# Start-up and x-load rework: LoRA folds staged in a spare weight half, x loads shared by two DMA queues, first weight transposes issued earlier

A Trainium2 kernel in raw Bass, reviewed for correctness before it was run.

## The reference

~~~python
import numpy as np
import jax
import jax.numpy as jnp
def _softmax(x, axis=-1):
    return jax.nn.softmax(x, axis=axis)
def _gelu(x):
    return jax.nn.gelu(x, approximate=True)
def _silu(x):
    return jax.nn.silu(x)
def _sigmoid(x):
    return jax.nn.sigmoid(x)
def _layernorm(x, axis=-1, eps=1e-05):
    m = jnp.mean(x, axis=axis, keepdims=True)
    v = jnp.var(x, axis=axis, keepdims=True)
    return (x - m) / jnp.sqrt(v + eps)
def _scatter_add(tgt, idx, src, axis=0):
    return tgt.at[idx].add(src)
def _segment_sum(src, seg, n):
    return jax.ops.segment_sum(src, seg, n)
kernel_name = 'mk_adaln_ffn_d1_seqx_r4_deb638'
def setup_inputs(seed: int=0):
    np.random.seed(seed)
    _w = jnp.asarray
    def _rec_inputs():
        import jax
        import jax.numpy as jnp
        _rk = jax.random.key(seed)
        x = -7.109e-05 + 0.9999 * jax.random.normal(jax.random.fold_in(_rk, 1), (128, 64, 1024), jnp.float32)
        _lenS = 64 - jax.random.randint(jax.random.fold_in(_rk, 7), (128,), 0, max(1, 64 // 4) + 1, jnp.int32)
        _lenS2 = 64 - jax.random.randint(jax.random.fold_in(_rk, 8), (128,), 0, max(1, 64 // 4) + 1, jnp.int32)
        itok_B_0_15 = jax.random.randint(jax.random.fold_in(_rk, 11), (128,), 0, 16, jnp.int32)
        return (x, itok_B_0_15)
    x, itok_B_0_15 = _rec_inputs()
    def _L0_cond_setup():
        import jax, jax.numpy as jnp
        import numpy as np
        MAX_LORAS = 16
        IN, OUT = (1024, 1024)
        B, S = (8, 512)
        key = jax.random.key(seed)
        k1, k2, k3 = jax.random.split(key, 3)
        x = jax.random.normal(k1, (B, S, IN), dtype=jnp.float32)
        adapter_ids = jax.random.randint(k2, (B,), 0, MAX_LORAS)
        weight = jax.random.normal(k3, (MAX_LORAS, OUT, IN), dtype=jnp.float32) * 0.02
        return {'x': x, 'adapter_ids': adapter_ids, 'weight': weight}
    _L0_cond_all = _L0_cond_setup()
    _L0_cond_in = {k: v for k, v in _L0_cond_all.items() if k in ('weight',)}
    del _L0_cond_all
    def _L0_ffn_setup():
        import jax, jax.numpy as jnp
        import numpy as np
        B_, S, D_IN, D_OUT = (4, 512, 1024, 1024)
        N, RANK, ALPHA = (8, 16, 32)
        SCALE = ALPHA / RANK
        key = jax.random.key(seed)
        kx, ka, kb, kw, kbias = jax.random.split(key, 5)
        x = jax.random.normal(kx, (B_, S, D_IN), dtype=jnp.float32)
        lora_A = jax.random.normal(ka, (N, RANK, D_IN), dtype=jnp.float32) * (1.0 / np.sqrt(D_IN))
        lora_B = jax.random.normal(kb, (N, D_OUT, RANK), dtype=jnp.float32) * (1.0 / np.sqrt(RANK))
        W = jax.random.normal(kw, (D_OUT, D_IN), dtype=jnp.float32) * (1.0 / np.sqrt(D_IN))
        bias = jax.random.normal(kbias, (D_OUT,), dtype=jnp.float32) * 0.01
        lora_weights = jnp.full((N,), 1.0 / N, dtype=jnp.float32)
        return {'x': x, 'lora_A': lora_A, 'lora_B': lora_B, 'W': W, 'bias': bias, 'lora_weights': lora_weights}
    _L0_ffn_all = _L0_ffn_setup()
    _L0_ffn_in = {k: v for k, v in _L0_ffn_all.items() if k in ('lora_A', 'lora_B', 'W', 'bias', 'lora_weights')}
    del _L0_ffn_all
    return {'x': x, 'itok_B_0_15': itok_B_0_15, 'L0_cond_weight': _L0_cond_in['weight'], 'L0_ffn_lora_A': _L0_ffn_in['lora_A'], 'L0_ffn_lora_B': _L0_ffn_in['lora_B'], 'L0_ffn_W': _L0_ffn_in['W'], 'L0_ffn_bias': _L0_ffn_in['bias'], 'L0_ffn_lora_weights': _L0_ffn_in['lora_weights']}
def reference(x, itok_B_0_15, L0_cond_weight, L0_ffn_lora_A, L0_ffn_lora_B, L0_ffn_W, L0_ffn_bias, L0_ffn_lora_weights):
    import jax
    import jax.numpy as jnp
    def _L0_cond_ref(x, adapter_ids, weight):
        import jax, jax.numpy as jnp
        import numpy as np
        MAX_LORAS = 16
        IN, OUT = (1024, 1024)
        B, S = (8, 512)
        w = weight[adapter_ids]
        return jnp.einsum('bsi,boi->bso', x, w)
    def _L0_ffn_ref(x, lora_A, lora_B, W, bias, lora_weights):
        import jax, jax.numpy as jnp
        import numpy as np
        B_, S, D_IN, D_OUT = (4, 512, 1024, 1024)
        N, RANK, ALPHA = (8, 16, 32)
        SCALE = ALPHA / RANK
        h = jnp.einsum('bsd,nrd->nbsr', x, lora_A)
        coef = (SCALE * lora_weights)[:, None, None]
        lora_out = jnp.einsum('nbsr,nor->bso', h, lora_B * coef)
        base = jnp.einsum('bsd,od->bso', x, W) + bias
        return base + lora_out
    x = x + _L0_ffn_ref(_L0_cond_ref(x, itok_B_0_15, L0_cond_weight), L0_ffn_lora_A, L0_ffn_lora_B, L0_ffn_W, L0_ffn_bias, L0_ffn_lora_weights)
    return x
_drawn_inputs = setup_inputs
def setup_inputs(seed=0):
    import zlib
    import numpy as np
    out = dict(_drawn_inputs(seed))
    spreads = {'L0_ffn_lora_weights': (0.125, 0.2)}
    factors = {'L0_ffn_bias': 7.464}
    for name, (base, spread) in spreads.items():
        noise = np.random.default_rng([zlib.crc32(name.encode()), seed]).standard_normal(out[name].shape)
        drawn = base * np.exp(spread * noise) if base else spread * noise
        out[name] = jnp.asarray(drawn.astype(out[name].dtype))
    for name, factor in factors.items():
        out[name] = (out[name] * factor).astype(out[name].dtype)
    return out
~~~

## The kernel before

This version passed the check below.

~~~python
import concourse.bass as bass
from concourse import mybir
from concourse.alu_op_type import AluOpType as ALU
from contextlib import ExitStack
def grouped_adaln_ffn_kernel(nc, x, ids, w, lora_a, lora_b, base_w, bias, lora_weights, out):
    f32, f32r, i32 = mybir.dt.float32, mybir.dt.float32r, mybir.dt.int32
    COPY = mybir.ActivationFunctionType.Copy
    AXX = mybir.AxisListType.X
    SAMPLES, TOK, D = x.shape
    EXPERTS = w.shape[0]
    NLORA, RANK, _ = lora_a.shape
    LORA_SCALE = 32 / RANK
    P = 128
    QUADS, BLK = 4, 32
    SEG = D // QUADS
    KT = D // P
    HALF = 512
    SLOTS = (SAMPLES + EXPERTS) // 2
    TILES = SAMPLES // 2
    POS = 2 * SLOTS
    CHUNKS = D // P
    LOADS = CHUNKS // 2
    TURN = 2
    RING = 4
    AHEAD = 3
    FOLDS = D // P
    assert NLORA * RANK == P and 2 * TOK == P and SLOTS % RING == 0 and TILES % RING == 0
    ctx = ExitStack()
    with ctx:
        def sb(name, shape, dt):
            return ctx.enter_context(nc.sbuf_tensor(name, shape, dt))
        def sem(name):
            return ctx.enter_context(nc.semaphore(name))
        weff = nc.dram_tensor("weff", [D, D], f32, kind="Internal").ap()
        y_scr = nc.dram_tensor("y_scr", [POS, QUADS, TOK, SEG], f32, kind="Internal").ap()
        EXPERT_BYTES = KT * D * 4
        base = -(-nc.sbuf_base // 64) * 64
        arena = sb("arena", [P, (4 * EXPERT_BYTES + base - nc.sbuf_base) // 4], f32)
        w_hi = nc.alloc_sbuf_tensor_at("w_hi", [P, 2, KT, D], f32r, offset=base)
        w_lo = nc.alloc_sbuf_tensor_at("w_lo", [P, 2, KT, D], f32r, offset=base + 2 * EXPERT_BYTES)
        spare = base + 3 * EXPERT_BYTES
        a_sb = nc.alloc_sbuf_tensor_at("a_sb", [P, D], f32, offset=spare)
        b_sb = nc.alloc_sbuf_tensor_at("b_sb", [P, FOLDS, NLORA, RANK], f32, offset=spare + 4 * D)
        bt_sb = nc.alloc_sbuf_tensor_at("bt_sb", [P, D], f32, offset=spare + 8 * D)
        w_raw = [sb(f"w_raw{b}", [P, 2 * P // BLK, SEG], f32) for b in range(2)]
        w_turn = [sb(f"w_turn{b}", [P, KT, P], f32) for b in range(TURN)]
        x_raw = [sb(f"x_raw{b}", [P, P // BLK, SEG], f32) for b in range(2)]
        x_turn = [sb(f"x_turn{h}", [P, KT // 2, P], f32) for h in range(2)]
        x_hi = [sb(f"x_hi{b}", [P, KT, P], f32r) for b in range(RING)]
        x_lo = [sb(f"x_lo{b}", [P, KT, P], f32r) for b in range(RING)]
        stage = [sb(f"stage{b}", [P, D], f32) for b in range(2)]
        bias_sb = w_raw[0][:, 0:D // SEG, :].rearrange("p m n -> p (m n)")
        spare_at = [spare + 12 * D]
        def scratch(name, shape, dt):
            n = 4
            for k in shape[1:]:
                n *= k
            at = spare_at[0]
            spare_at[0] += -(-n // 64) * 64
            assert spare_at[0] <= spare + EXPERT_BYTES
            return nc.alloc_sbuf_tensor_at(name, shape, dt, offset=at)
        ids_i = scratch("ids_i", [P, 1], i32)
        ids_f = scratch("ids_f", [P, 1], f32)
        iota_i = scratch("iota_i", [P, POS], i32)
        iota_f = scratch("iota_f", [P, POS], f32)
        chan_i = scratch("chan_i", [P, 1], i32)
        chan_f = scratch("chan_f", [P, 1], f32)
        onehot = scratch("onehot", [P, EXPERTS], f32)
        ones = scratch("ones", [P, P], f32)
        before = scratch("before", [P, P], f32)
        ident = scratch("ident", [P, P], f32)
        counts = scratch("counts", [P, 4, EXPERTS], f32)
        halves_i = scratch("halves_i", [P, EXPERTS], i32)
        scan = scratch("scan", [P, 2, 3, EXPERTS], f32)
        picked = scratch("picked", [P, 4, EXPERTS], f32)
        mine = scratch("mine", [P, 4], f32)
        vals = scratch("vals", [P, 6], f32)
        at_pos = scratch("at_pos", [P, POS], f32)
        at_order = scratch("at_order", [P, SAMPLES], f32)
        at_rank = scratch("at_rank", [P, EXPERTS + 1], f32)
        slot_sample = sb("slot_sample", [1, POS], i32)
        slot_rank = sb("slot_rank", [1, POS], i32)
        slot_opens = sb("slot_opens", [1, POS], i32)
        slot_used = sb("slot_used", [1, POS], i32)
        order_sample = sb("order_sample", [1, SAMPLES], i32)
        order_pos = sb("order_pos", [1, SAMPLES], i32)
        rank_expert = sb("rank_expert", [1, EXPERTS + 1], i32)
        n_ranks = sb("n_ranks", [1, 1], i32)
        coef = sb("coef", [P, 1], f32)
        scaled_coef = sb("scaled_coef", [P, 1], f32)
        ps = [ctx.enter_context(nc.psum_tensor(f"ps{b}", [P, D], f32)) for b in range(RING)]
        ids_loaded = sem("ids_loaded")
        lora_loaded = sem("lora_loaded")
        iotas = sem("iotas")
        routing = sem("routing")
        counted = sem("counted")
        listed = sem("listed")
        tables = sem("tables")
        b_turned = sem("b_turned")
        b_scaled = sem("b_scaled")
        coef_scaled = sem("coef_scaled")
        weff_ready = sem("weff_ready")
        w_loaded = [sem(f"w_loaded{b}") for b in range(2)]
        w_turned = sem("w_turned")
        w_rounded = sem("w_rounded")
        w_ready = sem("w_ready")
        x_loaded = [sem(f"x_loaded{b}") for b in range(2)]
        first_loaded = sem("first_loaded")
        y_loaded = [sem(f"y_loaded{b}") for b in range(2)]
        x_turned = sem("x_turned")
        x_rounded = sem("x_rounded")
        x_ready = sem("x_ready")
        tile_done = sem("tile_done")
        moved = sem("moved")
        stored = [sem(f"stored{b}") for b in range(2)]
        bias_loaded = sem("bias_loaded")
        rest_loaded = [sem(f"rest_loaded{b}") for b in range(2)]
        rest_biased = sem("rest_biased")
        out_added = sem("out_added")
        out_stored = [sem(f"out_stored{b}") for b in range(2)]
        route_steps = []
        block = ctx.enter_context(nc.Block())
        def entry(eng, table, i, top):
            return eng.value_load(table[0:1, bass.ds(i, 1)], min_val=0, max_val=top)
        @block.sync
        def _(sp):
            def load_expert(k, src, loads=range(LOADS)):
                for c in loads:
                    if not (isinstance(k, int) and k == 0 and c < 2):
                        sp.wait_ge(w_turned, k * CHUNKS + 2 * (c - 1))
                    rows = src[2 * c * P:2 * (c + 1) * P, :].rearrange("(m j) n -> j m n", j=BLK)
                    for q in range(QUADS):
                        sp.dma_start(w_raw[c % 2][BLK * q:BLK * (q + 1), :, :],
                                     rows[:, :, q * SEG:(q + 1) * SEG]).then_inc(w_loaded[c % 2], 16)
            def one(tensor, i):
                return tensor[bass.ds(i, 1)].rearrange("a s n -> (a s) n")
            def load_first_x():
                samples = [entry(sp, slot_sample, h, SAMPLES - 1) for h in range(2)]
                for h in range(2):
                    rows = x[bass.ds(samples[h], 1)].rearrange("a (j m) n -> (a j) m n", m=2)
                    for q in range(QUADS):
                        sp.dma_start(x_raw[0][BLK * q:BLK * (q + 1), 2 * h:2 * h + 2, :],
                                     rows[:, :, q * SEG:(q + 1) * SEG]).then_inc(first_loaded, 16)
            def load_y(t, group, u):
                b = (SLOTS + u) % 2
                pos = [entry(sp, order_pos, 2 * t + h, POS - 1) for h in range(2)]
                last = [u + EXPERTS // 2 - (p if isinstance(group, int) else 0) for p in range(2)]
                stores = [sp.snap(group * (32 * RING // 2) + 16 * (FOLDS // 2) + 32 * (last[p] // 2 + 1))
                          for p in range(2)]
                turned = sp.snap(2 * (t + SLOTS) - 2)
                for p in range(2):
                    sp.wait_ge(stored[p], stores[p])
                sp.wait_ge(x_turned, turned)
                for h in range(2):
                    sp.dma_start(x_raw[b][:, 2 * h:2 * h + 2, :].rearrange("p m n -> p (m n)"),
                                 y_scr[bass.ds(pos[h], 1)].rearrange("a q (j m) n -> (a q j) (m n)", m=2)
                                 ).then_inc(y_loaded[b], 16)
            def load_rest(t, b, stores=None):
                samples = [entry(sp, order_sample, 2 * t + h, SAMPLES - 1) for h in range(2)]
                if stores is not None:
                    sp.wait_ge(out_stored[b], stores)
                for h in range(2):
                    sp.dma_start(stage[b][h * TOK:(h + 1) * TOK, :], one(x, samples[h])).then_inc(rest_loaded[b], 16)
            def load_next_expert(slot):
                opens = entry(sp, slot_opens, 2 * slot, 1)
                with sp.If(opens > 0):
                    rank = entry(sp, slot_rank, 2 * slot, EXPERTS - 1)
                    load_rank(rank + 1)
                with sp.Else():
                    sp.nop()
            def load_rank(k):
                e = entry(sp, rank_expert, k, EXPERTS)
                with sp.If(e < EXPERTS):
                    load_expert(k, one(w, entry(sp, rank_expert, k, EXPERTS - 1)))
                with sp.Else():
                    sp.wait_ge(weff_ready, 16)
                    load_expert(k, weff)
                sp.nop()
            sp.dma_start(ids_i[:, :], ids.rearrange("(s a) -> s a", a=1)).then_inc(ids_loaded, 16)
            load_expert(0, w[0], range(0, LOADS // 2))
            sp.wait_ge(tables, 1)
            load_first_x()
            load_expert(0, w[0], range(LOADS // 2, LOADS))
            load_rank(1)
            with sp.Fori(0, SLOTS - AHEAD) as slot:
                load_next_expert(slot)
            for u in range(AHEAD):
                load_y(u, 0, u)
                load_next_expert(SLOTS - AHEAD + u)
            load_y(AHEAD, 0, AHEAD)
            ranks = entry(sp, n_ranks, 0, EXPERTS)
            sp.wait_ge(w_turned, ranks * CHUNKS + CHUNKS)
            sp.dma_start(bias_sb, bias.rearrange("(a n) -> a n", a=1).to_broadcast([P, D])).then_inc(bias_loaded, 16)
            for t in range(2):
                sp.wait_ge(stored[t], 16 * (FOLDS // 2) + 32 * (SLOTS // 2))
                load_rest(t, t)
            def out_step(g, u, last):
                t = g * RING + u
                if not last:
                    load_y(t + RING, g + 1, u)
                if not (last and u + 2 >= RING):
                    load_rest(t + 2, u % 2, g * (32 * RING // 2) + 32 * (u // 2 + 1))
            with sp.Fori(0, TILES // RING - 1) as g:
                for u in range(RING):
                    out_step(g, u, False)
            for u in range(RING):
                out_step(TILES // RING - 1, u, True)
            for b in range(2):
                sp.wait_ge(out_stored[b], 32 * TILES // 2)
        @block.gpsimd
        def _(pool):
            nc.gpsimd.iota(iota_i[:, :], [[1, POS]], base=0, channel_multiplier=0).then_inc(iotas, 1)
            nc.gpsimd.iota(chan_i[:, :], [[0, 1]], base=0, channel_multiplier=1).then_inc(iotas, 1)
            def load_x(n, b):
                samples = [entry(pool, slot_sample, 2 * n + h, SAMPLES - 1) for h in range(2)]
                if not (isinstance(n, int) and n < 2):
                    pool.wait_ge(x_turned, 2 * n - 2)
                for h in range(2):
                    rows = x[bass.ds(samples[h], 1)].rearrange("a (j m) n -> (a j) m n", m=2)
                    for q in range(QUADS):
                        pool.dma_start(x_raw[b][BLK * q:BLK * (q + 1), 2 * h:2 * h + 2, :],
                                       rows[:, :, q * SEG:(q + 1) * SEG]).then_inc(x_loaded[b], 16)
            pool.wait_ge(tables, 1)
            for n in range(1, RING):
                load_x(n, n % 2)
            for p in range(2):
                pool.wait_ge(stored[p], 16 * (FOLDS // 2))
            pool.dma_start(weff, base_w, accum_op=ALU.add, max_dma_last_dim=4 * D).then_inc(weff_ready, 16)
            with pool.Fori(RING // 2, SLOTS // 2) as g:
                for b in range(2):
                    load_x(2 * g + b, b)
            pool.wait_ge(bias_loaded, 16)
            with pool.Fori(0, TILES // 2) as g:
                for b in range(2):
                    pool.wait_ge(rest_loaded[b], g * 32 + 32)
                    nc.gpsimd.tensor_tensor(stage[b][:, :], stage[b][:, :],
                                            bias_sb, ALU.add).then_inc(rest_biased, 1)
        @block.scalar
        def _(act):
            for n in range(NLORA):
                act.dma_start(b_sb[:, :, n, :], lora_b[n].rearrange("(f p) r -> p f r", p=P)).then_inc(lora_loaded, 16)
            act.dma_start(a_sb[:, :], lora_a.rearrange("n r d -> (n r) d")).then_inc(lora_loaded, 16)
            for n in range(NLORA):
                act.dma_start(coef[n * RANK:(n + 1) * RANK, :],
                              lora_weights[n:n + 1].rearrange("(a b) -> a b", a=1).to_broadcast([RANK, 1])
                              ).then_inc(lora_loaded, 16)
            def round_w(k, par, chunks=range(CHUNKS)):
                for c in chunks:
                    act.wait_ge(w_turned, k * CHUNKS + (c + 1))
                    dst = w_hi[:, bass.ds(par, 1), :, c * P:(c + 1) * P].rearrange("p a t m -> p (a t) m")
                    nc.scalar.activation(dst, w_turn[c % TURN][:, :, :], COPY).then_inc(w_rounded, 1)
            def round_x(n, b):
                if not (isinstance(n, int) and n < RING):
                    act.wait_ge(tile_done, n + (FOLDS - RING + 1))
                for h in range(2):
                    act.wait_ge(x_turned, 2 * n + (h + 1))
                    nc.scalar.activation(x_hi[b][:, h * KT // 2:(h + 1) * KT // 2, :],
                                         x_turn[h][:, :, :], COPY).then_inc(x_rounded, 1)
            def round_next_expert(slot):
                opens = entry(act, slot_opens, 2 * slot, 1)
                with act.If(opens > 0):
                    rank = entry(act, slot_rank, 2 * slot, EXPERTS - 1)
                    act.wait_ge(tile_done, slot + FOLDS)
                    round_w(rank + 1, (rank + 1) % 2)
                with act.Else():
                    act.nop()
            def move_y(slot, u, g):
                act.wait_ge(tile_done, slot + (FOLDS + 1))
                act.wait_ge(stored[u % 2], g * (32 * RING // 2) + (16 * (FOLDS // 2) + 32 * (u // 2)))
                nc.scalar.activation(stage[u % 2][:, :], ps[u][:, :], COPY).then_inc(moved, 1)
                act.wait_ge(moved, slot + (FOLDS + 1))
                for h in range(2):
                    act.dma_start(y_scr[bass.ds(2 * slot + h, 1)].rearrange("a q s n -> s (a q) n"),
                                  stage[u % 2][h * TOK:(h + 1) * TOK, :].rearrange("s (q n) -> s q n", q=QUADS)
                                  ).then_inc(stored[u % 2], 16)
            act.wait_ge(lora_loaded, 16 * (2 * NLORA + 1))
            nc.scalar.activation(scaled_coef[:, :], coef[:, :], COPY, scale=LORA_SCALE).then_inc(coef_scaled, 1)
            act.wait_ge(coef_scaled, 1)
            act.wait_ge(b_turned, 1)
            nc.scalar.activation(bt_sb[:, :], ps[3][:, :], COPY, scale=scaled_coef[:, 0:1]).then_inc(b_scaled, 1)
            def move_fold(f):
                act.wait_ge(tile_done, f + 1)
                if f >= 2:
                    act.wait_ge(stored[f % 2], 16 * (f // 2))
                nc.scalar.activation(stage[f % 2][:, :], ps[f % RING][:, :], COPY).then_inc(moved, 1)
                act.wait_ge(moved, f + 1)
                act.dma_start(weff[f * P:(f + 1) * P, :], stage[f % 2][:, :]).then_inc(stored[f % 2], 16)
            for c in range(CHUNKS // 2):
                round_w(0, 0, [c])
                move_fold(2 * c)
                move_fold(2 * c + 1)
            round_x(0, 0)
            round_w(0, 0, range(CHUNKS // 2, CHUNKS))
            act.wait_ge(tile_done, FOLDS)
            act.wait_ge(tables, 1)
            for n in range(1, AHEAD):
                round_x(n, n)
            round_w(1, 1)
            with act.Fori(0, SLOTS // RING) as g:
                for u in range(RING):
                    slot = g * RING + u
                    round_x(slot + AHEAD, (u + AHEAD) % RING)
                    round_next_expert(slot)
                    move_y(slot, u, g)
            def out_step(g, u, last):
                t = g * RING + u
                if not (last and u + AHEAD >= RING):
                    round_x(t + (SLOTS + AHEAD), (u + AHEAD) % RING)
                act.wait_ge(out_added, t + 1)
                for h in range(2):
                    s = entry(act, order_sample, 2 * t + h, SAMPLES - 1)
                    act.dma_start(out[bass.ds(s, 1)].rearrange("a s n -> (a s) n"),
                                  stage[u % 2][h * TOK:(h + 1) * TOK, :]).then_inc(out_stored[u % 2], 16)
            with act.Fori(0, TILES // RING - 1) as g:
                for u in range(RING):
                    out_step(g, u, False)
            for u in range(RING):
                out_step(TILES // RING - 1, u, True)
        @block.vector
        def _(dve):
            step = [0]
            def link(ins):
                step[0] += 1
                ins.then_inc(routing, 1)
                dve.wait_ge(routing, step[0])
            tt, tsc, cp = nc.vector.tensor_tensor, nc.vector.tensor_scalar, nc.vector.tensor_copy
            link(nc.vector.memset(ones[:, :], 1.0))
            dve.wait_ge(iotas, 2)
            link(cp(iota_f[:, :], iota_i[:, :]))
            link(cp(chan_f[:, :], chan_i[:, :]))
            dve.wait_ge(ids_loaded, 16)
            link(cp(ids_f[:, :], ids_i[:, :]))
            link(tsc(before[:, :], iota_f[:, 0:P], chan_f[:, 0:1], None, ALU.is_gt))
            link(tsc(ident[:, :], iota_f[:, 0:P], chan_f[:, 0:1], None, ALU.is_equal))
            link(tsc(onehot[:, :], iota_f[:, 0:EXPERTS], ids_f[:, 0:1], None, ALU.is_equal))
            onehot_step = step[0]
            dve.wait_ge(counted, 1)
            link(cp(counts[:, 2, :], ps[0][:, 0:EXPERTS]))
            link(cp(counts[:, 3, :], ps[0][:, EXPERTS:2 * EXPERTS]))
            link(tsc(counts[:, 1, :], counts[:, 2, :], 0.0, None, ALU.is_gt))
            link(nc.vector.memset(counts[:, 1, 0:1], 1.0))
            link(tsc(halves_i[:, :], counts[:, 2, :], 1.0, None, ALU.add))
            link(tsc(halves_i[:, :], halves_i[:, :], 1, None, ALU.arith_shift_right))
            link(cp(counts[:, 0, :], halves_i[:, :]))
            link(cp(scan[:, 0, :, :], counts[:, 0:3, :]))
            src, d = 0, 1
            while d < EXPERTS:
                link(cp(scan[:, 1 - src, :, 0:d], scan[:, src, :, 0:d]))
                link(tt(scan[:, 1 - src, :, d:], scan[:, src, :, d:], scan[:, src, :, :EXPERTS - d], ALU.add))
                src, d = 1 - src, 2 * d
            link(cp(n_ranks[0:1, :], scan[0:1, src, 1, EXPERTS - 1:EXPERTS]))
            link(tt(counts[:, 0:3, :], scan[:, src, :, :], counts[:, 0:3, :], ALU.subtract))
            for i in range(4):
                link(tt(picked[:, i, :], counts[:, i, :], onehot[:, :], ALU.mult))
            link(nc.vector.reduce_sum(mine[:, :], picked[:, :, :], AXX))
            link(cp(vals[:, 0:1], chan_f[:, :]))
            link(cp(vals[:, 1:2], mine[:, 1:2]))
            link(nc.vector.memset(vals[:, 3:4], 1.0))
            link(tsc(vals[:, 4:5], mine[:, 0:1], 2.0, mine[:, 3:4], ALU.mult, ALU.add))
            order = picked[:, 0, 0:1]
            link(tt(order, mine[:, 2:3], mine[:, 3:4], ALU.add))
            leads = picked[:, 1, 0:1]
            link(tsc(leads, mine[:, 3:4], 0.0, None, ALU.is_equal))
            link(tsc(vals[:, 2:3], mine[:, 1:2], 0.5, leads, ALU.is_gt, ALU.mult))
            link(tsc(vals[:, 5:6], ids_f[:, :], float(-EXPERTS), leads, ALU.add, ALU.mult))
            link(tsc(at_pos[:, :], iota_f[:, 0:POS], vals[:, 4:5], None, ALU.is_equal))
            link(tsc(at_order[:, :], iota_f[:, 0:SAMPLES], order, None, ALU.is_equal))
            link(tsc(at_rank[:, :], iota_f[:, 0:EXPERTS + 1], mine[:, 1:2], None, ALU.is_equal))
            listed_step = step[0]
            dve.wait_ge(listed, 1)
            link(cp(slot_sample[:, :], ps[1][0:1, 0:POS]))
            link(cp(slot_rank[:, :], ps[1][0:1, POS:2 * POS]))
            link(cp(slot_opens[:, :], ps[1][0:1, 2 * POS:3 * POS]))
            link(cp(slot_used[:, :], ps[1][0:1, HALF:HALF + POS]))
            link(cp(order_sample[:, :], ps[1][0:1, HALF + POS:HALF + POS + SAMPLES]))
            link(cp(order_pos[:, :], ps[1][0:1, HALF + POS + SAMPLES:HALF + POS + 2 * SAMPLES]))
            link(tsc(rank_expert[:, :], ps[2][0:1, 0:EXPERTS + 1], float(EXPERTS), None, ALU.add))
            nc.vector.memset(counts[:, 0, 0:1], 0.0).then_inc(tables, 1)
            def turn_w(k, c):
                load, part = c // 2, c % 2
                if part == 0:
                    dve.wait_ge(w_loaded[load % 2], 16 * QUADS * (load // 2 + 1) + k * (16 * QUADS * LOADS // 2))
                if not (isinstance(k, int) and k == 0 and c < TURN):
                    dve.wait_ge(w_ready, k * CHUNKS + (c - TURN + 1))
                nc.vector.transpose(w_turn[c % TURN][:, :, :].rearrange("p t (m j) -> p m t j", j=BLK),
                                    w_raw[load % 2][:, part * P // BLK:(part + 1) * P // BLK, :].rearrange("p m (t i) -> p m t i", i=BLK)
                                    ).then_inc(w_turned, 1)
            def split_w(k, par, c):
                dve.wait_ge(w_rounded, k * CHUNKS + (c + 1))
                part = slice(c * P, (c + 1) * P)
                hi = w_hi[:, bass.ds(par, 1), :, part].rearrange("p a t m -> p (a t) m")
                lo = w_lo[:, bass.ds(par, 1), :, part].rearrange("p a t m -> p (a t) m")
                tt(lo, w_turn[c % TURN][:, :, :], hi, ALU.subtract).then_inc(w_ready, 1)
            def prepare_w(k, par, chunks=range(CHUNKS)):
                for c in chunks:
                    turn_w(k, c)
                    if c != chunks[0]:
                        split_w(k, par, c - 1)
                split_w(k, par, chunks[-1])
            def prepare_x(n, b, raw, load, loaded=x_loaded, loads=2 * QUADS):
                if isinstance(n, int) and n == 0:
                    dve.wait_ge(first_loaded, 16 * loads)
                else:
                    dve.wait_ge(loaded[raw], load * (16 * loads) + 16 * loads)
                for h in range(2):
                    if not (isinstance(n, int) and n == 0):
                        dve.wait_ge(x_ready, 2 * n + (h - 1))
                    ts = slice(h * KT // 2 * BLK, (h + 1) * KT // 2 * BLK)
                    for s in range(2):
                        last = nc.vector.transpose(
                            x_turn[h][:, :, s * TOK:(s + 1) * TOK].rearrange("p t (j m) -> p m t j", m=2),
                            x_raw[raw][:, 2 * s:2 * s + 2, ts].rearrange("p m (t i) -> p m t i", i=BLK))
                    last.then_inc(x_turned, 1)
                for h in range(2):
                    dve.wait_ge(x_rounded, 2 * n + (h + 1))
                    ts = slice(h * KT // 2, (h + 1) * KT // 2)
                    tt(x_lo[b][:, ts, :], x_turn[h][:, :, :], x_hi[b][:, ts, :], ALU.subtract).then_inc(x_ready, 1)
            def prepare_next_expert(slot):
                opens = entry(dve, slot_opens, 2 * slot, 1)
                with dve.If(opens > 0):
                    rank = entry(dve, slot_rank, 2 * slot, EXPERTS - 1)
                    prepare_w(rank + 1, (rank + 1) % 2)
                with dve.Else():
                    dve.nop()
            prepare_w(0, 0, range(0, CHUNKS // 2))
            prepare_x(0, 0, 0, 0)
            prepare_w(0, 0, range(CHUNKS // 2, CHUNKS))
            for n in range(1, AHEAD):
                prepare_x(n, n, n % 2, (n - 1) // 2)
            dve.wait_ge(tile_done, FOLDS)
            prepare_w(1, 1)
            with dve.Fori(0, SLOTS // RING - 1) as g:
                for u in range(RING):
                    slot = g * RING + u
                    v = u + AHEAD
                    prepare_x(slot + AHEAD, v % RING, v % 2, g * (RING // 2) + (v - 1) // 2)
                    prepare_next_expert(slot)
            for u in range(RING):
                slot = SLOTS - RING + u
                n = slot + AHEAD
                if n < SLOTS:
                    prepare_x(n, n % RING, n % 2, (n - 1) // 2)
                else:
                    prepare_x(n, n % RING, n % 2, (n - SLOTS) // 2, y_loaded, 2)
                prepare_next_expert(slot)
            def out_step(g, u, last):
                t = g * RING + u
                v = u + AHEAD
                if not (last and v >= RING):
                    prepare_x(t + (SLOTS + AHEAD), v % RING, v % 2, g * (RING // 2) + v // 2, y_loaded, 2)
                dve.wait_ge(tile_done, t + (FOLDS + SLOTS + 1))
                dve.wait_ge(rest_biased, t + 1)
                tt(stage[u % 2][:, :], ps[u][:, :], stage[u % 2][:, :], ALU.add).then_inc(out_added, 1)
            with dve.Fori(0, TILES // RING - 1) as g:
                for u in range(RING):
                    out_step(g, u, False)
            for u in range(RING):
                out_step(TILES // RING - 1, u, True)
            route_steps[:] = [onehot_step, listed_step]
        @block.tensor
        def _(pe):
            mm = nc.tensor.matmul
            onehot_step, listed_step = route_steps
            pe.wait_ge(routing, onehot_step)
            mm(ps[0][:, 0:EXPERTS], ones[:, :], onehot[:, :], start=True, stop=True)
            mm(ps[0][:, EXPERTS:2 * EXPERTS], before[:, :], onehot[:, :], start=True, stop=True).then_inc(counted, 1)
            pe.wait_ge(routing, listed_step)
            mm(ps[1][0:1, 0:POS], vals[:, 0:1], at_pos[:, :], start=True, stop=True)
            mm(ps[1][0:1, POS:2 * POS], vals[:, 1:2], at_pos[:, :], start=True, stop=True)
            mm(ps[1][0:1, 2 * POS:3 * POS], vals[:, 2:3], at_pos[:, :], start=True, stop=True)
            mm(ps[1][0:1, HALF:HALF + POS], vals[:, 3:4], at_pos[:, :], start=True, stop=True)
            mm(ps[1][0:1, HALF + POS:HALF + POS + SAMPLES], vals[:, 0:1], at_order[:, :], start=True, stop=True)
            mm(ps[1][0:1, HALF + POS + SAMPLES:HALF + POS + 2 * SAMPLES], vals[:, 4:5], at_order[:, :],
               start=True, stop=True)
            mm(ps[2][0:1, 0:EXPERTS + 1], vals[:, 5:6], at_rank[:, :], start=True, stop=True).then_inc(listed, 1)
            pe.wait_ge(lora_loaded, 16 * (2 * NLORA + 1))
            for f in range(FOLDS):
                last = nc.tensor.transpose(ps[3][:, f * P:(f + 1) * P],
                                           b_sb[:, f, :, :].rearrange("p n r -> p (n r)"), ident[:, :])
            last.then_inc(b_turned, 1)
            pe.wait_ge(b_scaled, 1)
            pe.wait_ge(tables, 1)
            for f in range(FOLDS):
                if f >= RING:
                    pe.wait_ge(moved, f - RING + 1)
                for half in range(2):
                    cols = slice(half * HALF, (half + 1) * HALF)
                    last = mm(ps[f % RING][:, cols], bt_sb[:, f * P:(f + 1) * P], a_sb[:, cols],
                              start=True, stop=True)
                last.then_inc(tile_done, 1)
            def products(b, par, ready):
                for half in range(2):
                    pe.wait_ge(w_ready, ready + (half + 1) * CHUNKS // 2)
                    cols = slice(half * HALF, (half + 1) * HALF)
                    for t in range(KT):
                        hi = w_hi[:, bass.ds(par, 1), t, cols].rearrange("p a m -> p (a m)")
                        lo = w_lo[:, bass.ds(par, 1), t, cols].rearrange("p a m -> p (a m)")
                        mm(ps[b][:, cols], x_hi[b][:, t, :], hi, start=t == 0, stop=False)
                        mm(ps[b][:, cols], x_hi[b][:, t, :], lo, start=False, stop=False)
                        last = mm(ps[b][:, cols], x_lo[b][:, t, :], hi, start=False, stop=t == KT - 1)
                last.then_inc(tile_done, 1)
            with pe.Fori(0, SLOTS // RING) as g:
                for u in range(RING):
                    slot = g * RING + u
                    used = entry(pe, slot_used, 2 * slot, 1)
                    pe.wait_ge(x_ready, 2 * slot + 2)
                    pe.wait_ge(moved, slot + (FOLDS - RING + 1))
                    with pe.If(used > 0):
                        rank = entry(pe, slot_rank, 2 * slot, EXPERTS - 1)
                        products(u, rank % 2, rank * CHUNKS)
                    with pe.Else():
                        for half in range(2):
                            last = mm(ps[u][:, half * HALF:(half + 1) * HALF], x_hi[u][:, 0, :],
                                      x_hi[u][:, 0:KT // 2, :], start=True, stop=True)
                        last.then_inc(tile_done, 1)
            ranks = entry(pe, n_ranks, 0, EXPERTS)
            par = pe.snap(ranks % 2)
            ready = pe.snap(ranks * CHUNKS)
            for u in range(RING):
                pe.wait_ge(x_ready, 2 * (SLOTS + u) + 2)
                pe.wait_ge(moved, FOLDS + SLOTS - RING + u + 1)
                products(u, par, ready)
            with pe.Fori(1, TILES // RING) as g:
                for u in range(RING):
                    t = g * RING + u
                    pe.wait_ge(x_ready, 2 * t + (2 * SLOTS + 2))
                    pe.wait_ge(out_added, t - (RING - 1))
                    products(u, par, ready)
_INS = ['x', 'itok_B_0_15', 'L0_cond_weight', 'L0_ffn_lora_A', 'L0_ffn_lora_B', 'L0_ffn_W', 'L0_ffn_bias',
        'L0_ffn_lora_weights']
_OUTS = [((128, 64, 1024), 'float32')]
def kernel(**inputs):
    import numpy as _np
    import concourse.bacc as _bacc
    from concourse import mybir as _mybir
    from concourse.bass_utils import run_bass_kernel_spmd as _run
    nc = _bacc.Bacc("TRN2", target_bir_lowering=False, num_devices=1)
    arrays, args = {}, []
    for name in _INS:
        a = _np.ascontiguousarray(inputs[name])
        arrays[f"in_{name}_dram"] = a
        args.append(nc.dram_tensor(f"in_{name}_dram", a.shape, _mybir.dt.from_np(a.dtype), kind="ExternalInput").ap())
    for i, (shape, dtype) in enumerate(_OUTS):
        dt = _mybir.dt.from_np(_np.dtype(dtype))
        args.append(nc.dram_tensor(f"out_{i}_dram", shape, dt, kind="ExternalOutput").ap())
    grouped_adaln_ffn_kernel(nc, *args)
    r = _run(nc, [arrays], core_ids=[0])
    return r.results[0]["out_0_dram"]
~~~

## The change

The change shortens the start-up phase and spreads the x traffic over two queues. The eight LoRA fold blocks are collected in `lora_sb`, which borrows the second half of `w_hi` before any expert uses it, and go to `weff` in two large DMAs. The base weights are then added by eight row-block accumulates. Each x tile is loaded half from the Pool queue and half from the SP queue, and the vector engine transposes the first two weight chunks while the routing lists are still being built.

~~~diff
--- before.py
+++ after.py
@@ -37,8 +37,9 @@
         base = -(-nc.sbuf_base // 64) * 64
         arena = sb("arena", [P, (4 * EXPERT_BYTES + base - nc.sbuf_base) // 4], f32)
         w_hi = nc.alloc_sbuf_tensor_at("w_hi", [P, 2, KT, D], f32r, offset=base)
         w_lo = nc.alloc_sbuf_tensor_at("w_lo", [P, 2, KT, D], f32r, offset=base + 2 * EXPERT_BYTES)
+        lora_sb = nc.alloc_sbuf_tensor_at("lora_sb", [P, FOLDS, D], f32, offset=base + EXPERT_BYTES)
         spare = base + 3 * EXPERT_BYTES
         a_sb = nc.alloc_sbuf_tensor_at("a_sb", [P, D], f32, offset=spare)
         b_sb = nc.alloc_sbuf_tensor_at("b_sb", [P, FOLDS, NLORA, RANK], f32, offset=spare + 4 * D)
         bt_sb = nc.alloc_sbuf_tensor_at("bt_sb", [P, D], f32, offset=spare + 8 * D)
@@ -103,10 +104,9 @@
         w_loaded = [sem(f"w_loaded{b}") for b in range(2)]
         w_turned = sem("w_turned")
         w_rounded = sem("w_rounded")
         w_ready = sem("w_ready")
-        x_loaded = [sem(f"x_loaded{b}") for b in range(2)]
-        first_loaded = sem("first_loaded")
+        x_loaded = [[sem(f"x{h}_loaded{b}") for b in range(2)] for h in range(2)]
         y_loaded = [sem(f"y_loaded{b}") for b in range(2)]
         x_turned = sem("x_turned")
         x_rounded = sem("x_rounded")
         x_ready = sem("x_ready")
@@ -121,8 +121,15 @@
         route_steps = []
         block = ctx.enter_context(nc.Block())
         def entry(eng, table, i, top):
             return eng.value_load(table[0:1, bass.ds(i, 1)], min_val=0, max_val=top)
+        def load_sample(eng, n, b, h, sample):
+            if not (isinstance(n, int) and n < 2):
+                eng.wait_ge(x_turned, 2 * n - 2)
+            rows = x[bass.ds(sample, 1)].rearrange("a (j m) n -> (a j) m n", m=2)
+            for q in range(QUADS):
+                eng.dma_start(x_raw[b][BLK * q:BLK * (q + 1), 2 * h:2 * h + 2, :],
+                              rows[:, :, q * SEG:(q + 1) * SEG]).then_inc(x_loaded[h][b], 16)
         @block.sync
         def _(sp):
             def load_expert(k, src, loads=range(LOADS)):
                 for c in loads:
@@ -133,20 +140,16 @@
                         sp.dma_start(w_raw[c % 2][BLK * q:BLK * (q + 1), :, :],
                                      rows[:, :, q * SEG:(q + 1) * SEG]).then_inc(w_loaded[c % 2], 16)
             def one(tensor, i):
                 return tensor[bass.ds(i, 1)].rearrange("a s n -> (a s) n")
-            def load_first_x():
-                samples = [entry(sp, slot_sample, h, SAMPLES - 1) for h in range(2)]
-                for h in range(2):
-                    rows = x[bass.ds(samples[h], 1)].rearrange("a (j m) n -> (a j) m n", m=2)
-                    for q in range(QUADS):
-                        sp.dma_start(x_raw[0][BLK * q:BLK * (q + 1), 2 * h:2 * h + 2, :],
-                                     rows[:, :, q * SEG:(q + 1) * SEG]).then_inc(first_loaded, 16)
+            def load_second_x(n, b):
+                sample = entry(sp, slot_sample, 2 * n + 1, SAMPLES - 1)
+                load_sample(sp, n, b, 1, sample)
             def load_y(t, group, u):
                 b = (SLOTS + u) % 2
                 pos = [entry(sp, order_pos, 2 * t + h, POS - 1) for h in range(2)]
                 last = [u + EXPERTS // 2 - (p if isinstance(group, int) else 0) for p in range(2)]
-                stores = [sp.snap(group * (32 * RING // 2) + 16 * (FOLDS // 2) + 32 * (last[p] // 2 + 1))
+                stores = [sp.snap(group * (32 * RING // 2) + 16 + 32 * (last[p] // 2 + 1))
                           for p in range(2)]
                 turned = sp.snap(2 * (t + SLOTS) - 2)
                 for p in range(2):
                     sp.wait_ge(stored[p], stores[p])
@@ -172,28 +175,34 @@
                 e = entry(sp, rank_expert, k, EXPERTS)
                 with sp.If(e < EXPERTS):
                     load_expert(k, one(w, entry(sp, rank_expert, k, EXPERTS - 1)))
                 with sp.Else():
-                    sp.wait_ge(weff_ready, 16)
+                    sp.wait_ge(weff_ready, 16 * FOLDS)
                     load_expert(k, weff)
                 sp.nop()
             sp.dma_start(ids_i[:, :], ids.rearrange("(s a) -> s a", a=1)).then_inc(ids_loaded, 16)
             load_expert(0, w[0], range(0, LOADS // 2))
             sp.wait_ge(tables, 1)
-            load_first_x()
+            for n in range(2):
+                load_second_x(n, n)
             load_expert(0, w[0], range(LOADS // 2, LOADS))
+            load_second_x(2, 0)
             load_rank(1)
-            with sp.Fori(0, SLOTS - AHEAD) as slot:
-                load_next_expert(slot)
+            load_second_x(3, 1)
+            with sp.Fori(0, (SLOTS - RING) // 2) as g:
+                for b in range(2):
+                    load_second_x(2 * g + (RING + b), b)
+                    load_next_expert(2 * g + b)
+            load_next_expert(SLOTS - RING)
             for u in range(AHEAD):
                 load_y(u, 0, u)
                 load_next_expert(SLOTS - AHEAD + u)
             load_y(AHEAD, 0, AHEAD)
             ranks = entry(sp, n_ranks, 0, EXPERTS)
             sp.wait_ge(w_turned, ranks * CHUNKS + CHUNKS)
             sp.dma_start(bias_sb, bias.rearrange("(a n) -> a n", a=1).to_broadcast([P, D])).then_inc(bias_loaded, 16)
             for t in range(2):
-                sp.wait_ge(stored[t], 16 * (FOLDS // 2) + 32 * (SLOTS // 2))
+                sp.wait_ge(stored[t], 16 + 32 * (SLOTS // 2))
                 load_rest(t, t)
             def out_step(g, u, last):
                 t = g * RING + u
                 if not last:
@@ -210,26 +219,24 @@
         @block.gpsimd
         def _(pool):
             nc.gpsimd.iota(iota_i[:, :], [[1, POS]], base=0, channel_multiplier=0).then_inc(iotas, 1)
             nc.gpsimd.iota(chan_i[:, :], [[0, 1]], base=0, channel_multiplier=1).then_inc(iotas, 1)
-            def load_x(n, b):
-                samples = [entry(pool, slot_sample, 2 * n + h, SAMPLES - 1) for h in range(2)]
-                if not (isinstance(n, int) and n < 2):
-                    pool.wait_ge(x_turned, 2 * n - 2)
-                for h in range(2):
-                    rows = x[bass.ds(samples[h], 1)].rearrange("a (j m) n -> (a j) m n", m=2)
-                    for q in range(QUADS):
-                        pool.dma_start(x_raw[b][BLK * q:BLK * (q + 1), 2 * h:2 * h + 2, :],
-                                       rows[:, :, q * SEG:(q + 1) * SEG]).then_inc(x_loaded[b], 16)
+            def load_first_x(n, b):
+                sample = entry(pool, slot_sample, 2 * n, SAMPLES - 1)
+                load_sample(pool, n, b, 0, sample)
             pool.wait_ge(tables, 1)
-            for n in range(1, RING):
-                load_x(n, n % 2)
+            for n in range(AHEAD):
+                load_first_x(n, n % 2)
             for p in range(2):
-                pool.wait_ge(stored[p], 16 * (FOLDS // 2))
-            pool.dma_start(weff, base_w, accum_op=ALU.add, max_dma_last_dim=4 * D).then_inc(weff_ready, 16)
+                pool.wait_ge(stored[p], 16)
+            for f in range(FOLDS):
+                rows = slice(f * P, (f + 1) * P)
+                pool.dma_start(weff[rows, :], base_w[rows, :], accum_op=ALU.add,
+                               max_dma_last_dim=4 * D).then_inc(weff_ready, 16)
+            load_first_x(AHEAD, AHEAD % 2)
             with pool.Fori(RING // 2, SLOTS // 2) as g:
                 for b in range(2):
-                    load_x(2 * g + b, b)
+                    load_first_x(2 * g + b, b)
             pool.wait_ge(bias_loaded, 16)
             with pool.Fori(0, TILES // 2) as g:
                 for b in range(2):
                     pool.wait_ge(rest_loaded[b], g * 32 + 32)
@@ -265,9 +272,9 @@
                 with act.Else():
                     act.nop()
             def move_y(slot, u, g):
                 act.wait_ge(tile_done, slot + (FOLDS + 1))
-                act.wait_ge(stored[u % 2], g * (32 * RING // 2) + (16 * (FOLDS // 2) + 32 * (u // 2)))
+                act.wait_ge(stored[u % 2], g * (32 * RING // 2) + (16 + 32 * (u // 2)))
                 nc.scalar.activation(stage[u % 2][:, :], ps[u][:, :], COPY).then_inc(moved, 1)
                 act.wait_ge(moved, slot + (FOLDS + 1))
                 for h in range(2):
                     act.dma_start(y_scr[bass.ds(2 * slot + h, 1)].rearrange("a q s n -> s (a q) n"),
@@ -279,19 +286,27 @@
             act.wait_ge(b_turned, 1)
             nc.scalar.activation(bt_sb[:, :], ps[3][:, :], COPY, scale=scaled_coef[:, 0:1]).then_inc(b_scaled, 1)
             def move_fold(f):
                 act.wait_ge(tile_done, f + 1)
-                if f >= 2:
-                    act.wait_ge(stored[f % 2], 16 * (f // 2))
-                nc.scalar.activation(stage[f % 2][:, :], ps[f % RING][:, :], COPY).then_inc(moved, 1)
-                act.wait_ge(moved, f + 1)
-                act.dma_start(weff[f * P:(f + 1) * P, :], stage[f % 2][:, :]).then_inc(stored[f % 2], 16)
-            for c in range(CHUNKS // 2):
+                nc.scalar.activation(lora_sb[:, f, :], ps[f % RING][:, :], COPY).then_inc(moved, 1)
+                if f % (FOLDS // 2) == FOLDS // 2 - 1:
+                    act.wait_ge(moved, f + 1)
+                    half = f // (FOLDS // 2)
+                    act.dma_start(weff[half * HALF:(half + 1) * HALF, :].rearrange("(f p) n -> p f n", p=P),
+                                  lora_sb[:, half * FOLDS // 2:(half + 1) * FOLDS // 2, :]).then_inc(stored[half], 16)
+            folds = iter(range(FOLDS))
+            for c, n in enumerate((1, 1, 1, 2)):
                 round_w(0, 0, [c])
-                move_fold(2 * c)
-                move_fold(2 * c + 1)
+                for _ in range(n):
+                    move_fold(next(folds))
             round_x(0, 0)
-            round_w(0, 0, range(CHUNKS // 2, CHUNKS))
+            for c in range(CHUNKS // 2, CHUNKS):
+                round_w(0, 0, [c])
+                for f in folds:
+                    move_fold(f)
+                    break
+            for p in range(2):
+                act.wait_ge(stored[p], 16)
             act.wait_ge(tile_done, FOLDS)
             act.wait_ge(tables, 1)
             for n in range(1, AHEAD):
                 round_x(n, n)
@@ -323,8 +338,17 @@
                 step[0] += 1
                 ins.then_inc(routing, 1)
                 dve.wait_ge(routing, step[0])
             tt, tsc, cp = nc.vector.tensor_tensor, nc.vector.tensor_scalar, nc.vector.tensor_copy
+            def turn_w(k, c):
+                load, part = c // 2, c % 2
+                if part == 0:
+                    dve.wait_ge(w_loaded[load % 2], 16 * QUADS * (load // 2 + 1) + k * (16 * QUADS * LOADS // 2))
+                if not (isinstance(k, int) and k == 0 and c < TURN):
+                    dve.wait_ge(w_ready, k * CHUNKS + (c - TURN + 1))
+                nc.vector.transpose(w_turn[c % TURN][:, :, :].rearrange("p t (m j) -> p m t j", j=BLK),
+                                    w_raw[load % 2][:, part * P // BLK:(part + 1) * P // BLK, :].rearrange("p m (t i) -> p m t i", i=BLK)
+                                    ).then_inc(w_turned, 1)
             link(nc.vector.memset(ones[:, :], 1.0))
             dve.wait_ge(iotas, 2)
             link(cp(iota_f[:, :], iota_i[:, :]))
             link(cp(chan_f[:, :], chan_i[:, :]))
@@ -366,8 +390,10 @@
             link(tsc(at_pos[:, :], iota_f[:, 0:POS], vals[:, 4:5], None, ALU.is_equal))
             link(tsc(at_order[:, :], iota_f[:, 0:SAMPLES], order, None, ALU.is_equal))
             link(tsc(at_rank[:, :], iota_f[:, 0:EXPERTS + 1], mine[:, 1:2], None, ALU.is_equal))
             listed_step = step[0]
+            for c in range(TURN):
+                turn_w(0, c)
             dve.wait_ge(listed, 1)
             link(cp(slot_sample[:, :], ps[1][0:1, 0:POS]))
             link(cp(slot_rank[:, :], ps[1][0:1, POS:2 * POS]))
             link(cp(slot_opens[:, :], ps[1][0:1, 2 * POS:3 * POS]))
@@ -375,34 +401,24 @@
             link(cp(order_sample[:, :], ps[1][0:1, HALF + POS:HALF + POS + SAMPLES]))
             link(cp(order_pos[:, :], ps[1][0:1, HALF + POS + SAMPLES:HALF + POS + 2 * SAMPLES]))
             link(tsc(rank_expert[:, :], ps[2][0:1, 0:EXPERTS + 1], float(EXPERTS), None, ALU.add))
             nc.vector.memset(counts[:, 0, 0:1], 0.0).then_inc(tables, 1)
-            def turn_w(k, c):
-                load, part = c // 2, c % 2
-                if part == 0:
-                    dve.wait_ge(w_loaded[load % 2], 16 * QUADS * (load // 2 + 1) + k * (16 * QUADS * LOADS // 2))
-                if not (isinstance(k, int) and k == 0 and c < TURN):
-                    dve.wait_ge(w_ready, k * CHUNKS + (c - TURN + 1))
-                nc.vector.transpose(w_turn[c % TURN][:, :, :].rearrange("p t (m j) -> p m t j", j=BLK),
-                                    w_raw[load % 2][:, part * P // BLK:(part + 1) * P // BLK, :].rearrange("p m (t i) -> p m t i", i=BLK)
-                                    ).then_inc(w_turned, 1)
             def split_w(k, par, c):
                 dve.wait_ge(w_rounded, k * CHUNKS + (c + 1))
                 part = slice(c * P, (c + 1) * P)
                 hi = w_hi[:, bass.ds(par, 1), :, part].rearrange("p a t m -> p (a t) m")
                 lo = w_lo[:, bass.ds(par, 1), :, part].rearrange("p a t m -> p (a t) m")
                 tt(lo, w_turn[c % TURN][:, :, :], hi, ALU.subtract).then_inc(w_ready, 1)
             def prepare_w(k, par, chunks=range(CHUNKS)):
                 for c in chunks:
-                    turn_w(k, c)
+                    if not (isinstance(k, int) and k == 0 and c < TURN):
+                        turn_w(k, c)
                     if c != chunks[0]:
                         split_w(k, par, c - 1)
                 split_w(k, par, chunks[-1])
-            def prepare_x(n, b, raw, load, loaded=x_loaded, loads=2 * QUADS):
-                if isinstance(n, int) and n == 0:
-                    dve.wait_ge(first_loaded, 16 * loads)
-                else:
-                    dve.wait_ge(loaded[raw], load * (16 * loads) + 16 * loads)
+            def prepare_x(n, b, raw, load, loaded=x_loaded, loads=QUADS):
+                for sems in loaded:
+                    dve.wait_ge(sems[raw], load * (16 * loads) + 16 * loads)
                 for h in range(2):
                     if not (isinstance(n, int) and n == 0):
                         dve.wait_ge(x_ready, 2 * n + (h - 1))
                     ts = slice(h * KT // 2 * BLK, (h + 1) * KT // 2 * BLK)
@@ -425,30 +441,31 @@
             prepare_w(0, 0, range(0, CHUNKS // 2))
             prepare_x(0, 0, 0, 0)
             prepare_w(0, 0, range(CHUNKS // 2, CHUNKS))
             for n in range(1, AHEAD):
-                prepare_x(n, n, n % 2, (n - 1) // 2)
-            dve.wait_ge(tile_done, FOLDS)
+                prepare_x(n, n, n % 2, n // 2)
+            for p in range(2):
+                dve.wait_ge(stored[p], 16)
             prepare_w(1, 1)
             with dve.Fori(0, SLOTS // RING - 1) as g:
                 for u in range(RING):
                     slot = g * RING + u
                     v = u + AHEAD
-                    prepare_x(slot + AHEAD, v % RING, v % 2, g * (RING // 2) + (v - 1) // 2)
+                    prepare_x(slot + AHEAD, v % RING, v % 2, g * (RING // 2) + v // 2)
                     prepare_next_expert(slot)
             for u in range(RING):
                 slot = SLOTS - RING + u
                 n = slot + AHEAD
                 if n < SLOTS:
-                    prepare_x(n, n % RING, n % 2, (n - 1) // 2)
+                    prepare_x(n, n % RING, n % 2, n // 2)
                 else:
-                    prepare_x(n, n % RING, n % 2, (n - SLOTS) // 2, y_loaded, 2)
+                    prepare_x(n, n % RING, n % 2, (n - SLOTS) // 2, [y_loaded], 2)
                 prepare_next_expert(slot)
             def out_step(g, u, last):
                 t = g * RING + u
                 v = u + AHEAD
                 if not (last and v >= RING):
-                    prepare_x(t + (SLOTS + AHEAD), v % RING, v % 2, g * (RING // 2) + v // 2, y_loaded, 2)
+                    prepare_x(t + (SLOTS + AHEAD), v % RING, v % 2, g * (RING // 2) + v // 2, [y_loaded], 2)
                 dve.wait_ge(tile_done, t + (FOLDS + SLOTS + 1))
                 dve.wait_ge(rest_biased, t + 1)
                 tt(stage[u % 2][:, :], ps[u][:, :], stage[u % 2][:, :], ALU.add).then_inc(out_added, 1)
             with dve.Fori(0, TILES // RING - 1) as g:
~~~

## The check

The check is the build for the chip, then a run in the instruction-level simulator with its race detector on. The run must end, and the outputs must be finite and agree with the reference within bounds. The ways it can end:

A. it passes
B. a data race: two accesses to the same memory (SBUF, PSUM or DRAM) that nothing orders, a PSUM bank conflict among them
C. a semaphore race: a wait that different increments can meet, or an increment or clear that is not ordered with a wait and can change what the wait sees
D. deadlock or hang: instructions wait on each other for ever, whether the build finds the cycle, the simulator stops, or the run times out
E. NaN or inf turns up in an output or on the way
F. wrong values: finite, but they differ from the reference by more than the check allows
G. a read of memory that was never written or still holds another tile's data, or an access out of bounds
H. the build refuses the kernel: no space, an operand or instruction that the hardware rules do not allow, or a check of the builder such as low-precision accumulation
I. the chip stops the program with an error

## The review, before the run

Constants: SLOTS 72, TILES 64, CHUNKS 8, LOADS 4, FOLDS 8, RING 4, AHEAD 3.

**`lora_sb` over `w_hi` parity 1 (least trusted).**
- It covers `base+EB` to `base+2EB`, exactly `w_hi[:,1]`. It touches neither the routing scratch at `base+3EB` nor parity 0, which is being filled at the same time.
- ScalarE writes it in `move_fold`, and the two weff DMAs read it. The next writer is `round_w(1, 1)`, and ScalarE runs `act.wait_ge(stored[p], 16)` for both halves first.
- Each DMA is preceded by `act.wait_ge(moved, f + 1)`, so 4 and then 8 copies have landed.
- The iterator moves folds 0–4 with chunks 0–3 and folds 5, 6, 7 with chunks 4, 5, 6. Chunk 7 finds it empty.

**`w_lo` parity 1 over scratch, `a_sb` and `bt_sb`.**
- DVE dropped `wait_ge(tile_done, FOLDS)`. Its new `stored[1] >= 16` follows fold 7's copy, which waited for `tile_done` 8.
- `split_w(1,1,c)` also waits for `w_rounded`, which ScalarE raises only after its own `tile_done` wait.

**`stored` base, 64 to 16.**
- Each parity now gets one fold DMA. `load_y`, `move_y`, the `load_rest` prologue and the Pool wait all use 16.
- Y stores cannot meet the fold waits in place of the fold DMA, because ScalarE itself waits for 16 before issuing any y store.

**weff.** Pool waits for both halves, then accumulates into eight disjoint row blocks. SP waits for `16 * FOLDS` = 128, the full total, so partial completions cannot satisfy it.

**x loads.**
- Pool alone increments `x_loaded[0][b]` and SP alone increments `x_loaded[1][b]`, 64 per tile each.
- Pool covers 0–2, 3, then 4–71. SP covers 0, 1, 2, 3, then `2*g+4+b` = 4–71.
- Buffer `n%2` is refilled after `x_turned >= 2n-2`, when tile n-2 is fully transposed.
- DVE's load index is now `n//2`. In the loop, `4g+u+3` gives `2g+v//2`. Tile 71 waits for 36·64 = 2304, which is all 36 odd tiles.
- The y path passes `[y_loaded], 2`, and its counts are unchanged.

**Deadlock from SP now carrying x.**
- `load_rank(1)` waits for `w_turned` up to 12, so DVE must pass `prepare_x(2)`. `load_second_x(2, 0)` is issued before it.
- At step s, SP issues x tile s+4 and then the expert for slot s. DVE needs only x tile s+3 before `prepare_next_expert(s)`.
- The wait for tile s+4 needs tile s+2 transposed, which is DVE's step s-1. That step's expert load is already issued, so every edge points backwards.
- Expert slots: the loop covers 0–67, then 68, then 69–71, so none is lost or repeated.
- Pool's `stored` waits come before x tile 3, but the folds need only x tile 0. Nothing depends on tile 3 there.

**Early `turn_w(0, 0..1)`.**
- They wait for `w_loaded[0] >= 64`, which SP issues before its `tables` wait. PE's `listed` does not depend on them.
- `prepare_w` skips exactly those two chunks, so `w_turned` still counts eight per expert.
- SP's reload of `w_raw[0]` waits for 2. `split_w` reads `w_turn` only after `w_rounded`.

**PSUM.** PE reuses `ps[f%4]` after `moved >= f-3`, and slot u waits for `moved >= u+5`. The early transposes do not touch PSUM. The fold copies move from `stage` to `lora_sb` but read the same banks behind the same `tile_done` wait.

**Build rules and values.**
- The weff DMA has matching `[128,4,1024]` shapes, with partitions in dim 0 of the SBUF side. Row `f*P+p` takes `lora_sb[p,f]`, which is correct.
- The accumulate stays on GpSimd, where the Trainium skill's "DMA: Bandwidth & Descriptors" page requires it.
- The f32/f32r aliasing has a precedent in the scratch over `w_lo`. One more semaphore is used.
- The arithmetic is unchanged, and unused slots still load sample 0.

Chances: A 89%, B 3%, C 2%, D 3%, E 0.5%, F 1%, G 0.5%, H 1%, I 0%.

Forecast: A

## The result

The version passed the check.

## Why

The pass covers both the race detector and the values, for the inputs that were drawn. The riskiest places hold for these reasons.

**`lora_sb` in the second half of `w_hi`.** `EXPERT_BYTES` is 8·1024·4 = 32768 per partition, so `offset=base + EXPERT_BYTES` covers exactly parity 1.
- The two fold DMAs read it after `act.wait_ge(moved, f + 1)` with f = 3 and f = 7, so 4 and then 8 copies have landed.
- The next writer is `round_w(1, 1)` on the same engine. It stands behind `act.wait_ge(stored[p], 16)` for both halves.
- A second wait also guards it: `round_w(1, 1)` needs `w_turned` 9, which DVE raises in `prepare_w(1, 1)` after its own `dve.wait_ge(stored[p], 16)`. With both waits gone, ScalarE could round expert rank 1 over bytes a fold DMA is still reading (not run).

**Scratch under `w_lo` parity 1.** `a_sb` and `bt_sb` are read by the fold matmuls.
- DVE gave up `dve.wait_ge(tile_done, FOLDS)`, but `stored[1]` reaches 16 only after `move_fold(7)`, which waited for `tile_done` 8.
- `split_w` also waits for `w_rounded`, and ScalarE keeps its own `act.wait_ge(tile_done, FOLDS)` before `round_w(1, 1)`.

**The new base of `stored`.** Each of the two semaphores now gets one fold DMA, so 64 became 16 at every user. Suppose the Pool wait had stayed at 64.
- Pool's `load_first_x(AHEAD, AHEAD % 2)`, for tile 3, comes after that wait.
- ScalarE calls `round_x(slot + AHEAD, ...)` for tile 3 before the first `move_y`, and only y stores could lift `stored` above 16.
- ScalarE would wait for tile 3 and Pool for a y store: a deadlock (not run).

**Two issuers of x.** `x_loaded[h][b]` has one issuer per h, with 4·16 = 64 per tile.
- A refill of buffer b waits for `x_turned >= 2n - 2`, and DVE raised that only after it had seen the older tile's full count. Two tiles are therefore never in flight on one semaphore.
- Tile 0 now counts on these semaphores, so the load index moved from `(n - 1) // 2` to `n // 2`. With the old index, tile 2 would wait for 64, which tile 0 had already supplied, and DVE could transpose a buffer still being filled (not run).
- In the loop, n = 4g + u + 3 gives n // 2 = 2g + v // 2. Tile 71 waits for 2304 = 36·64.

**SP as an x queue.** `load_second_x(2, 0)` precedes `load_rank(1)`.
- `load_rank(1)` waits for `w_turned` 10 at its third load. That needs `prepare_w(1, 1)`, which follows `prepare_x` of tile 2.
- In the other order SP and DVE would wait on each other (not run).
- In the loop, before slot s's expert, SP waits for tile s + 2 to be turned. DVE does that at the start of step s - 1, and all it needs was issued earlier.
- The loop covers slots 0 to 67, then come 68 and 69 to 71. The x tiles are 0 to 3 and 4 to 71.

**Base weights.** The eight accumulates touch disjoint rows after both fold stores. The reader waits for `16 * FOLDS` = 128, the whole total, so no subset of completions passes it.

**Early transposes.** SP issues the first two expert-0 loads before its `tables` wait, so DVE can turn chunks 0 and 1 before it raises `tables`. `prepare_w` skips those two, which keeps `w_turned` at eight per expert.

The evidence does not settle whether start-up became faster. It also does not cover other expert assignments than the drawn ones, which could take other branches of `load_rank`. No variant with a wait removed was run.

## On a chip

The simulator pass does not settle how the eight GpSimd accumulates into `weff` and the x loads from two issuers behave or overlap on hardware; no chip run is shown. The code waits for full completion counts before each dependent access, which is the ordering the Trainium skill's page "DMA: Bandwidth & Descriptors" asks for. That page also says all issuers share the same 16 DMA engines, so splitting the x loads need not raise bandwidth.

## The review in hindsight

The forecast was right. The deciding steps were the two orderings around borrowed memory (`lora_sb` under parity 1 of `w_hi`, and the scratch under `w_lo`) and the walk along SP's program order. The walk showed "every edge points backwards" after placing `load_second_x(2, 0)` before `load_rank(1)`. The x counts were carried to the last tile with a real number, 2304.

One step was thinner than it reads: "the folds need only x tile 0". Among x tiles that is right, but in ScalarE's order folds 5, 6 and 7 also stand behind `round_w` of chunks 4, 5 and 6. Those need the second half of expert 0's weights from SP. Pool's `stored` wait therefore also depends on `load_expert(0, w[0], range(LOADS // 2, LOADS))`.

The conclusion survives. SP reaches that line after x tiles 0 and 1, whose loads carry no `x_turned` wait. The two loads then wait for `w_turned` 2 and 4, which DVE supplies from the first half of the weights.

## What to carry to other kernels

When a stream of loads is split over two issuing queues, give each queue its own semaphore per buffer, recompute every wait from the new increments, and carry the count to the last tile. When a queue takes on a second kind of work, walk its program order against each engine it waits on, since a load placed after a wait that depends on it is a deadlock. When scratch borrows a buffer that is not yet in use, find the first later writer and check that it waits, directly or through another engine, for the completion of every DMA and engine instruction that uses the scratch. Where several DMAs in flight together raise one semaphore, wait for their full total, because the Trainium skill's "DMA: Bandwidth & Descriptors" page says that intermediate values do not tell which bytes have landed.
